# A change to a kernel

A Trainium2 kernel in raw Bass. Each change is traced through the code before it is run; then its result is given, and at the end why.

## The inputs

From the reference program:

~~~python
kernel_name = 'mk_adaln_d1_jaxref_r8_7af9f9'
~~~

The reference program's inputs, by name, type and shape:

~~~text
L0_attn_x: float32 [8, 512, 128]
L0_attn_ln_g: float32 [128]
L0_attn_ln_b: float32 [128]
L0_attn_W_qkv: float32 [128, 384]
L0_attn_b_qkv: float32 [384]
L0_attn_W_gate: float32 [128, 128]
L0_attn_b_gate: float32 [128]
L0_attn_W_proj: float32 [128, 128]
L0_attn_b_proj: float32 [128]
L0_ffn_w12: float32 [8, 512, 128]
L0_ffn_w3: float32 [8, 128, 256]
L0_ffn_gate_w: float32 [8, 128]
L0_c: float32 [8, 128]
L0_wmod: float32 [128, 768]
~~~

## The kernel

This version passes the check below. Parts that the changes do not touch are left out, as marked.

~~~python
import concourse.bass as bass
from concourse import mybir
from contextlib import ExitStack
import math
def adaln_block(nc, x, ln_g, ln_b, w_qkv, b_qkv, w_gate, b_gate, w_proj, b_proj, w12, w3, gate_w, c, wmod, out):
    fp32 = mybir.dt.float32
    f32r = mybir.dt.float32r
    ALU = mybir.AluOpType
    ACT = mybir.ActivationFunctionType
    AX = mybir.AxisListType
    B, T, D = x.shape
    NT = T // 128
    HEADS, DH = 16, D // 16
    E, H2, _ = w12.shape
    H = H2 // 2
    KH = H // 128
    EPS = 1e-5
    LN_EXP_SET = 6
    G_, LB_, BQ_, BK_, BV_, BG_, BP_, C_, GW_ = 0, 1, 2, 3, 4, 5, 6, 7, 7 + B
    NROWS = 7 + B + E
    SA, CA, GA, SB, CB, GB = range(6)
    M = E * KH
    DIFF = 11
    LINKS = 18
    FRONT_D = [[0], [1], [2, 3], [4], [5, 6], [7, 8], [9], [10, 11], [12], [13], [14], [15], [], [], [], []]
    LAG_J = 4
    LAG = 3
    RING = 4
    prob_dram = nc.dram_tensor("prob_scratch", (B, E, T), fp32).ap()
    ctx = ExitStack()
    with ctx:
        def sb(name, shape, dt=fp32):
            return ctx.enter_context(nc.sbuf_tensor(name, shape, dt))
        def sem(name):
            return ctx.enter_context(nc.semaphore(name))
        def two(name, shape, dt=fp32):
            return [sb(f"{name}{n}", shape, dt) for n in range(2)]
# ... lines 38 to 53 left out
        wqkv_g = sb("wqkv_g", [128, 3 * D])
        wgate_sb = sb("wgate_sb", [128, D])
        wproj_sb = sb("wproj_sb", [128, D])
        bias_qkv = sb("bias_qkv", [128, 3])
# ... lines 58 to 76 left out
        xn = two("xn", [128, NT, D])
        hT = two("hT", [128, T])
        sq = sb("sq", [128, T])
        expz = sb("expz", [128, T])
# ... lines 81 to 103 left out
        NW = 4
# ... lines 105 to 134 left out
        bank = [ctx.enter_context(nc.psum_tensor(f"bank{n}", [128, 512], fp32)) for n in range(8)]
        names = """x_first x_rest small_in wqkv_in wgate_in wproj_in wmod_in
            ident0 ident_ready consts selects cols_p cols_ready siluc modp setup_v biasp projp projj wsetup
            stats1_done meanvar1_done vareps1_done rstd1_done xn_done xnT_done hT_done hc_p z_p hc_done sg_done expz_done softplus_done shift_done
            sq_done var_p lnvar_done rstd2_done gm_p lngm_done invgm_done xh_done gate_done k_p v_p q_p
            tk_done uk_done k_done tq_done uq_done q_done vhi_done vlo_done ksum_done qk_done den_p lnden_done
            invden_done qn_done vrep_p kv_done kvsum_done qkvj_done y_p yT_done x2T_p x2_done
            cstats_done cmeanvar_done cvareps_done crstd_done cxn_done cxnT_done h2T_done h2hi_done h2lo_done
# ... lines 143 to 147 left out
        PRIMED = {"x2T_p", "x2_done", "outT_done", "outT_p",
                  "res_done"}
        def prime(eng, *names):
            for name in names:
                eng.sem_inc(s[name], 1)
        def wait(eng, name, count):
            if isinstance(count, int) and count <= 0:
                return
            eng.wait_ge(s[name], count + 1 if name in PRIMED else count)
        def pipelined(eng, step, lead=True):
            if lead:
                step(-1, 1, False, True, False)
            step(0, 0, True, True, False)
            with eng.Fori(1, B - 2, 2) as b:
                step(b, 1, True, True, True)
                step(b + 1, 0, True, True, True)
            step(B - 1, 1, True, False, True)
            step(B, 0, False, False, True)
        def lagged(b, p, i, lag, has_back, has_old, M=M):
            if i >= lag:
                return [(b, p, i - lag)] if has_back else []
            return [(b - 1, 1 - p, M + i - lag)] if has_old else []
        def lagged_j(b, p, j, lag, has_back, has_old):
            return lagged(b, p, j, lag, has_back, has_old, DH)
        def batch(buf, b):
            return buf[:, bass.ds(b * T, T)]
        def tiles(buf, b):
            return buf[:, bass.ds(b * NT, NT), :]
        def column(buf2d, b):
            return buf2d[:, bass.ds(b, 1)]
        @block.sync
        def _(sp):
# ... lines 180 to 184 left out
            sp.wait_ge(s["small_in"], 16 * 7)
            sp.dma_start(wgate_sb[:, :], w_gate).then_inc(s["wgate_in"], 16)
            sp.dma_start(wqkv_sb[:, :], w_qkv).then_inc(s["wqkv_in"], 16)
            sp.dma_start(x_all[:, 2 * NT:, :], x_t[:, 2 * NT:, :]).then_inc(s["x_rest"], 16)
            def load_expert(e, q):
                wait(sp, "w12T_p", e - 1)
                wait(sp, "w3T_p", e - 1)
                sp.dma_start(w12_nat[q][:, :, :], w12[bass.ds(e, 1)].rearrange("e (a p) d -> p (e a) d", p=128))\
                    .then_inc(s[f"w12_in{q}"], 16)
                sp.dma_start(w3_nat[q][:, :], w3[bass.ds(e, 1)].rearrange("e d h -> d (e h)"))\
                    .then_inc(s[f"w3_in{q}"], 16)
# ... lines 196 to 200 left out
            def spread(f):
                wait(sp, "probT_done", f + 1)
                sp.dma_start(prob_dram[bass.ds(f, 1)].rearrange("b e t -> (b e) t"), probT[:, :])\
                    .then_inc(s["prob_out"], 16)
                sp.wait_ge(s["prob_out"], 16 * (f + 1))
                sp.sem_inc(s["prob_passed"], 1)
                for e in range(E):
                    wait(sp, "pup_done", f * M + (e + 1 - RING) * KH)
                    sp.dma_start(batch(prob_row, e % RING),
                                 prob_dram[bass.ds(f, 1), e, :].to_broadcast([128, T])).then_inc(s[f"p_in{e % RING}"], 16)
            def store(b, p):
                wait(sp, "res_done", b + 1)
                sp.dma_start(out_t[:, bass.ds(b * NT, NT), :], out_sb[p]).then_inc(s["stored"], 16)
# ... lines 214 to 224 left out
        def _(pool):
# ... lines 226 to 247 left out
            def rstd_of(prefix, f, p):
                wait(pool, f"{prefix}meanvar_done", f + 1)
                wait(pool, f"{prefix}xn_done", f - 1)
                pool.tensor_tensor(vareps[p][:, :], meanvar[p][:, :, 1], eps_tiles[:, 0:NT], ALU.add)\
                    .then_inc(s[f"{prefix}vareps_done"], 1)
                wait(pool, f"{prefix}vareps_done", f + 1)
                pool.tensor_tensor(rstd[p][:, :], vareps[p][:, :], minus_half[:, 0:NT], ALU.pow)\
                    .then_inc(s[f"{prefix}rstd_done"], 1)
            pool.wait_ge(s["consts"], 4)
            def first_rstd_of(tokens, n):
                pool.wait_ge(s["meanvar1_done"], n)
                pool.tensor_tensor(first_vareps[:, tokens], first_meanvar[:, tokens, 1], eps_tiles[:, tokens], ALU.add)\
                    .then_inc(s["vareps1_done"], 1)
                pool.wait_ge(s["vareps1_done"], n)
                pool.tensor_tensor(first_rstd[:, tokens], first_vareps[:, tokens], minus_half[:, tokens], ALU.pow)\
                    .then_inc(s["rstd1_done"], 1)
            first_rstd_of(slice(0, 2 * NT), 1)
            def front_d(f, fp, i):
                if i == 1:
                    rstd_of("c", f, fp)
                if i == 11:
                    wait(pool, "route", f * LINKS + (DIFF + 1))
                    pool.tensor_tensor(ratio[:, :], euler[:, :], diff[:, :], ALU.pow).then_inc(s["ratio_done"], 1)
            def step_b(b, p, has_back, has_front, has_old):
                f, fp = b + 1, 1 - p
                for j in range(DH):
                    if j == 2 and has_back:
                        wait(pool, "ksum_done", b + 1)
                        wait(pool, "q_done", b + 1)
                        wait(pool, "den_p", b)
                        pool.tensor_tensor(qk[:, :], ksum[:, :], qT[p][:, :], ALU.mult).then_inc(s["qk_done"], 1)
                    if j == 4 and has_back:
                        wait(pool, "invden_done", b + 1)
                        pool.tensor_tensor(qn[p][:, :], qT[p][:, :], inv_den[:, :], ALU.mult)\
                            .then_inc(s["qn_done"], 1)
                    if j == 4 and has_front:
                        wait(pool, "rstd2_done", f + 1)
                        wait(pool, "q_p", f)
                        pool.tensor_tensor(xh[:, :], hc[:, :], rstd2[:, :], ALU.mult).then_inc(s["xh_done"], 1)
                    for pb, pp, pj in lagged_j(b, p, j, LAG_J, has_back, has_old):
                        wait(pool, "kvsum_done", pb * DH + (pj + 1))
                        wait(pool, "y_p", pb * DH + (pj + 1 - NW))
                        wait(pool, "qn_done", pb + 1)
                        pool.tensor_tensor(qkv_j[pj % NW][:, :], kvsum[pj % 2][:, :], qn[pp][:, :], ALU.mult)\
                            .then_inc(s["qkvj_done"], 1)
                    if j == 4 and has_front:
                        wait(pool, "invgm_done", f + 1)
                        wait(pool, "tq_done", f)
                        pool.tensor_tensor(gate[:, :], sg[:, :], inv_gm[:, :], ALU.mult).then_inc(s["gate_done"], 1)
                        if isinstance(f, int) and f == 0:
                            first_rstd_of(slice(2 * NT, B * NT), 2)
                    if not has_front:
                        for i in FRONT_D[j if has_back else DH + j]:
                            front_d(0, 0, i)
            pipelined(pool, step_b)
            def step_d(b, p, has_back, has_front, has_old):
                f, fp = b + 1, 1 - p
                for i in range(M):
                    for pb, pp, pi in lagged(b, p, i, LAG, has_back, has_old):
                        wait(pool, "silu_done", pb * M + (pi + 1))
                        wait(pool, "pup_done", pb * M + (pi + 1))
                        pool.tensor_tensor(act_h[pi % RING][:, :], act_h[pi % RING][:, :], pup[pi % 2][:, :], ALU.mult)\
                            .then_inc(s["hid_done"], 1)
                    if has_front:
                        front_d(f, fp, i)
            pipelined(pool, step_d, lead=False)
        @block.scalar
        def _(act):
            prime(act, "outT_done")
            act.dma_start(rows[G_:G_ + 1, :], ln_g.rearrange("(a d) -> a d", a=1)).then_inc(s["small_in"], 16)
            act.dma_start(rows[LB_:LB_ + 1, :], ln_b.rearrange("(a d) -> a d", a=1)).then_inc(s["small_in"], 16)
            act.dma_start(rows[BQ_:BQ_ + 3, :], b_qkv.rearrange("(a d) -> a d", a=3)).then_inc(s["small_in"], 16)
            act.dma_start(rows[BG_:BG_ + 1, :], b_gate.rearrange("(a d) -> a d", a=1)).then_inc(s["small_in"], 16)
            act.dma_start(rows[BP_:BP_ + 1, :], b_proj.rearrange("(a d) -> a d", a=1)).then_inc(s["small_in"], 16)
            act.dma_start(rows[C_:C_ + B, :], c).then_inc(s["small_in"], 16)
            act.dma_start(rows[GW_:GW_ + E, :], gate_w).then_inc(s["small_in"], 16)
            act.wait_ge(s["cols_ready"], 1)
            act.activation(silu_c[:, :], cols[:, C_:C_ + B], ACT.Silu).then_inc(s["siluc"], 1)
            act.wait_ge(s["projp"], 1)
            act.activation(proj_j[:, 0:DH // 2, :], bank[5][:, :].rearrange("p (b d) -> p b d", d=D), ACT.Copy)
            act.activation(proj_j[:, DH // 2:DH, :], bank[6][:, :].rearrange("p (b d) -> p b d", d=D), ACT.Copy)\
                .then_inc(s["projj"], 1)
            def prepare(e):
                wait(act, "w12T_p", e + 1)
                act.activation(w12_hi[:, bass.ds(e * H2, H2)], bank[3][:, :], ACT.Copy).then_inc(s["w12hi_done"], 1)
                wait(act, "w3T_p", e + 1)
                act.activation(w3_hi[:, bass.ds(e * H, H)], bank[4][:, 0:H], ACT.Copy)\
                    .then_inc(s["w3hi_done"], 1)
            def front_d(f, fp, i, to):
                if i == 5:
                    wait(act, "cxnT_done", f + 1)
                    wait(act, "h2lo_done", f - 1)
                    wait(act, "score_p", f - 1)
                    act.activation(hT[fp][:, :], to[:, :], ACT.Identity, bias=column(mod[:, SB, :], f),
                                   scale=column(mod[:, CB, :], f)).then_inc(s["h2T_done"], 1)
                if i == 8:
                    wait(act, "h2T_done", f + 1)
                    wait(act, "up_p", (f - 1) * M)
                    act.activation(h2_hi[fp][:, :], hT[fp][:, :], ACT.Copy).then_inc(s["h2hi_done"], 1)
                if i == 15:
                    wait(act, "probT_p", f + 1)
                    wait(act, "prob_out", 16 * f)
                    act.activation(probT[:, :], to[0:E, :], ACT.Copy).then_inc(s["probT_done"], 1)
            def step_b(b, p, has_back, has_front, has_old):
                f, fp = b + 1, 1 - p
                if has_front:
                    act.wait_ge(s["shift_done"], 1 if isinstance(f, int) and f < 2 else 2)
                    wait(act, "xnT_done", f - 1)
                    for t in range(NT):
                        last = act.activation(xn[fp][:, t, :], x_all[:, bass.ds(f * NT + t, 1), :], ACT.Identity,
                                              bias=column(first_shift, f * NT + t), scale=column(first_rstd, f * NT + t))
                    last.then_inc(s["xn_done"], 1)
                    act.wait_ge(s["wsetup"], 7)
                    wait(act, "xnT_done", f + 1)
                    wait(act, "z_p", f - 1)
                    act.activation(hT[fp][:, :], bank[0][:, :], ACT.Identity, bias=column(mod[:, SA, :], f),
                                   scale=column(mod[:, CA, :], f)).then_inc(s["hT_done"], 1)
                if has_front:
                    wait(act, "hc_p", f + 1)
                    wait(act, "xh_done", f)
                    act.activation(hc[:, :], bank[1][:, :], ACT.Copy).then_inc(s["hc_done"], 1)
                    wait(act, "var_p", f)
                    act.activation(sq[:, :], bank[1][:, :], ACT.Square).then_inc(s["sq_done"], 1)
                    if isinstance(f, int) and f == 0:
                        act.add_instruction(mybir.InstLoadActFuncSet(
                            name=nc.get_next_instruction_name(), act_func_set_id=LN_EXP_SET,
                            engine=mybir.EngineType.Activation))
                        act.wait_ge(s["setup_v"], 1)
                    wait(act, "z_p", f + 1)
                    act.activation(expz[:, :], bank[2][:, :], ACT.Exp, bias=minus_bg[:, :], scale=-1.0)\
                        .then_inc(s["expz_done"], 1)
                    wait(act, "expz_done", f + 1)
                    act.activation(expz[:, :], expz[:, :], ACT.Ln, bias=1.0).then_inc(s["softplus_done"], 1)
                if has_back:
                    wait(act, "den_p", b + 1)
                    act.activation(ln_den[:, :], bank[3][:, :], ACT.Ln, bias=eps_col[:, :]).then_inc(s["lnden_done"], 1)
                    wait(act, "lnden_done", b + 1)
                    wait(act, "qn_done", b)
                    act.activation(inv_den[:, :], ln_den[:, :], ACT.Exp, scale=-1.0).then_inc(s["invden_done"], 1)
                if has_front:
                    wait(act, "var_p", f + 1)
                    act.activation(ln_var[:, :], bank[1][:, :], ACT.Ln, bias=eps_col[:, :]).then_inc(s["lnvar_done"], 1)
                    wait(act, "softplus_done", f + 1)
                    wait(act, "gate_done", f)
                    act.activation(sg[:, :], expz[:, :], ACT.Exp, scale=-1.0).then_inc(s["sg_done"], 1)
                    wait(act, "lnvar_done", f + 1)
                    act.activation(rstd2[:, :], ln_var[:, :], ACT.Exp, scale=-0.5).then_inc(s["rstd2_done"], 1)
                if has_back:
                    prepare(b)
                if has_front:
                    wait(act, "gm_p", f + 1)
                    act.activation(ln_gm[:, :], bank[0][:, :], ACT.Ln, bias=eps_col[:, :]).then_inc(s["lngm_done"], 1)
                    wait(act, "lngm_done", f + 1)
                    act.activation(inv_gm[:, :], ln_gm[:, :], ACT.Exp, scale=-1.0).then_inc(s["invgm_done"], 1)
                if not has_front:
                    for i in range(6) if has_back else [M - 1]:
                        front_d(0, 0, i, bank[0])
                if has_old:
                    wait(act, "y_p", b * DH)
                    wait(act, "x2T_p", b - 1)
                    act.activation(yT[:, :], bank[7][:, :], ACT.Identity, bias=column(ga_bp, b - 1),
                                   scale=column(ga, b - 1)).then_inc(s["yT_done"], 1)
                if has_front:
                    wait(act, "v_p", f + 1)
                    wait(act, "vrep_p", f * DH - DH)
                    act.activation(v_hi[fp][:, :], bank[4][:, :], ACT.Identity, bias=bias_qkv[:, 2:3])\
                        .then_inc(s["vhi_done"], 1)
                if has_back and not has_front:
                    for i in range(6, M - 1):
                        front_d(0, 0, i, bank[0])
            pipelined(act, step_b)
            act.wait_ge(s["uk_done"], B)
            act.wait_ge(s["kv_done"], B * DH)
            act.wait_ge(s["vrep_p"], B * DH)
            def step_d(b, p, has_back, has_front, has_old):
                f, fp = b + 1, 1 - p
                for i in range(M):
                    for pb, pp, pi in lagged(b, p, i, LAG, has_back, has_old):
                        wait(act, "up_p", pb * M + (pi + 1))
                        wait(act, "hidlo_done", pb * M + (pi + 1 - RING))
                        act.activation(act_h[pi % RING][:, :], bank[pi % 2 * 2][:, :], ACT.Silu)\
                            .then_inc(s["silu_done"], 1)
                    for pb, pp, pi in lagged(b, p, i, LAG + 2, has_back, has_old):
                        wait(act, "hid_done", pb * M + (pi + 1))
                        wait(act, "down_p", pb * M + (pi + 1 - RING))
                        act.activation(hid_hi[pi % RING][:, :], act_h[pi % RING][:, :], ACT.Copy)\
                            .then_inc(s["hidhi_done"], 1)
                    if i == LAG + 4 and has_old:
                        wait(act, "down_p", b * M)
                        wait(act, "outT_p", b - 1)
                        act.activation(yT[:, :], bank[4 + (1 - p)][:, :], ACT.Copy, scale=column(gb, b - 1))\
                            .then_inc(s["outT_done"], 1)
                    if has_front:
                        front_d(f, fp, i, bank[6])
            pipelined(act, step_d, lead=False)
        @block.vector
        def _(dve):
            prime(dve, "x2_done", "res_done")
            def statistics(tokens):
                for t in tokens:
                    last = dve.bn_stats(first_stats[:, t, :], x_all[:, t, :])
                last.then_inc(s["stats1_done"], 1)
                dve.wait_ge(s["stats1_done"], 1 if tokens[0] == 0 else 2)
                for t in tokens:
                    last = dve.bn_aggr(first_meanvar[:, t, :], first_stats[:, t, :])
                last.then_inc(s["meanvar1_done"], 1)
            def shift(tokens, n):
                dve.wait_ge(s["rstd1_done"], n)
                dve.scalar_tensor_tensor(first_shift[:, tokens], first_meanvar[:, tokens, 0], -1.0,
                                         first_rstd[:, tokens], ALU.mult, ALU.mult).then_inc(s["shift_done"], 1)
            dve.wait_ge(s["x_first"], 16)
            statistics(range(0, 2 * NT))
            shift(slice(0, 2 * NT), 1)
            dve.memset(eps_col[:, :], EPS).then_inc(s["wsetup"], 1)
            dve.wait_ge(s["cols_p"], 1)
            dve.tensor_copy(cols[:, :], bank[0][:, 0:NROWS]).then_inc(s["cols_ready"], 1)
            dve.wait_ge(s["ident_ready"], 1)
            dve.tensor_scalar(centre[:, :], ident[:, :], -1.0 / D, 1.0, ALU.add, ALU.mult).then_inc(s["wsetup"], 1)
            dve.wait_ge(s["selects"], 4)
            dve.tensor_copy(sel_r[:, :, :], sel[:, :, :]).then_inc(s["wsetup"], 1)
            dve.tensor_copy(iota_e[:, :], iota_i[:, :]).then_inc(s["wsetup"], 1)
            dve.wait_ge(s["modp"], 1)
            dve.tensor_copy(mod[:, :, :], bank[1][:, 0:6 * B].rearrange("p (c b) -> p c b", b=B)).then_inc(s["wsetup"], 1)
            dve.wait_ge(s["wsetup"], 5)
            for ch in (CA, CB):
                dve.tensor_scalar(mod[:, ch, :], mod[:, ch, :], 1.0, None, ALU.add).then_inc(s["wsetup"], 1)
            dve.tensor_scalar(minus_bg[:, :], cols[:, BG_:BG_ + 1], -1.0, None, ALU.mult).then_inc(s["wsetup"], 1)
            g_raw = mod[:, GA:GB + 1:GB - GA, :]
            dve.tensor_scalar(g_sign[:, :, :], g_raw, 0.0, 2.0, ALU.is_ge, ALU.mult).then_inc(s["wsetup"], 1)
            dve.wait_ge(s["wsetup"], 9)
            dve.scalar_tensor_tensor(g_abs[:, :, :], g_sign[:, :, :], -1.0, g_raw, ALU.add, ALU.mult)\
                .then_inc(s["wsetup"], 1)
            dve.wait_ge(s["wsetup"], 10)
            dve.tensor_scalar(g_abs[:, :, :], g_abs[:, :, :], 0.25, None, ALU.max).then_inc(s["wsetup"], 1)
            dve.wait_ge(s["wsetup"], 11)
            dve.scalar_tensor_tensor(g_ab[:, :, :], g_sign[:, :, :], -1.0, g_abs[:, :, :], ALU.add, ALU.mult)\
                .then_inc(s["wsetup"], 1)
            dve.wait_ge(s["wsetup"], 12)
            dve.tensor_scalar(ga_bp[:, :], ga, cols[:, BP_:BP_ + 1], None, ALU.mult).then_inc(s["wsetup"], 1)
            dve.wait_ge(s["wqkv_in"], 16)
            dve.tensor_scalar(wqkv_g[:, :], wqkv_sb[:, :], cols[:, G_:G_ + 1], None, ALU.mult).then_inc(s["wsetup"], 1)
            dve.wait_ge(s["biasp"], 1)
            dve.tensor_tensor(bias_qkv[:, :], bank[4][:, 0:3], cols[:, BQ_:BQ_ + 3], ALU.add).then_inc(s["wsetup"], 1)
            dve.wait_ge(s["wsetup"], 15)
            dve.memset(stats[0][:, :, :], 0.0).then_inc(s["setup_v"], 1)
            dve.wait_ge(s["setup_v"], 1)
            def batch_stats(prefix, f, fp):
                for t in range(NT):
                    last = dve.bn_stats(stats[fp][:, t, :], x_all[:, bass.ds(f * NT + t, 1), :])
                last.then_inc(s[f"{prefix}stats_done"], 1)
                wait(dve, f"{prefix}stats_done", f + 1)
                wait(dve, f"{prefix}vareps_done", f - 1)
                dve.memset(spare[:, :], 0.0)
                for t in range(NT):
                    last = dve.bn_aggr(meanvar[fp][:, t, :], stats[fp][:, t, :])
                last.then_inc(s[f"{prefix}meanvar_done"], 1)
            def normalise(b, p, meanvar, rstd):
                for t in range(NT):
                    last = dve.tensor_scalar(xn[p][:, t, :], x_all[:, bass.ds(b * NT + t, 1), :],
                                             meanvar[:, t, 0:1], rstd[:, t:t + 1], ALU.subtract, ALU.mult)
                return last
            def prepare(e):
                w, w3 = bass.ds(e * H2, H2), bass.ds(e * H, H)
                wait(dve, "w12hi_done", e + 1)
                dve.tensor_tensor(w12_lo[:, w], bank[3][:, :], w12_hi[:, w].bitcast(fp32), ALU.subtract)\
                    .then_inc(s["w12lo_done"], 1)
                wait(dve, "w3hi_done", e + 1)
                dve.tensor_tensor(w3_lo[:, w3], bank[4][:, 0:H], w3_hi[:, w3].bitcast(fp32), ALU.subtract)\
                    .then_inc(s["w3lo_done"], 1)
            full = [128, NT, E]
            each = iota_e[:, :].unsqueeze(1).to_broadcast(full)
            def wide(t):
                return t[:, :].unsqueeze(2).to_broadcast(full)
            def route(f, first, ops):
                for n, op in enumerate(ops):
                    wait(dve, "route", f * LINKS + (first + n))
                    if first + n == DIFF + 1:
                        wait(dve, "ratio_done", f + 1)
                    op().then_inc(s["route"], 1)
            def first_max(scores, best, index, onehot):
                return [lambda: dve.tensor_reduce(best[:, :], scores[:, :, :], AX.X, ALU.max),
                        lambda: dve.tensor_tensor(rank[:, :, :], scores[:, :, :], wide(best), ALU.is_lt),
                        lambda: dve.scalar_tensor_tensor(rank[:, :, :], rank[:, :, :], float(E), each, ALU.mult,
                                                         ALU.add),
                        lambda: dve.tensor_reduce(index[:, :], rank[:, :, :], AX.X, ALU.min),
                        lambda: dve.tensor_tensor(onehot[:, :, :], each, wide(index), ALU.is_equal)]
# ... lines 534 to 544 left out
            def front_d(f, fp, i, to):
# ... lines 546 to 551 left out
                if i == 12:
                    wait(dve, "h2hi_done", f + 1)
                    wait(dve, "up_p", (f - 1) * M)
                    dve.tensor_tensor(h2_lo[fp][:, :], hT[fp][:, :], h2_hi[fp][:, :].bitcast(fp32),
                                      ALU.subtract).then_inc(s["h2lo_done"], 1)
                if i == 7:
# ... lines 558 to 565 left out
            def step_b(b, p, has_back, has_front, has_old):
                f, fp = b + 1, 1 - p
                for j in range(DH):
# ... lines 569 to 579 left out
                    if j == 0 and has_back:
                        wait(dve, "q_p", b + 1)
                        dve.scalar_tensor_tensor(tq[:, :], bank[2][:, :], bias_qkv[:, 0:1], gate[:, :],
                                                 ALU.add, ALU.mult).then_inc(s["tq_done"], 1)
                        wait(dve, "k_done", b + 1)
                        wait(dve, "qk_done", b)
                        dve.tensor_tensor_scan(ksum[:, :], kT[p][:, :], kT[p][:, :], 0.0, ALU.add, ALU.bypass)\
                            .then_inc(s["ksum_done"], 1)
                    if j == 1 and has_back:
                        wait(dve, "tq_done", b + 1)
                        dve.scalar_tensor_tensor(uq[:, :], tq[:, :], 0.0, tq[:, :], ALU.max, ALU.mult)\
                            .then_inc(s["uq_done"], 1)
# ... lines 592 to 608 left out
                        dve.scalar_tensor_tensor(v_lo[fp][:, :], bank[4][:, :], bias_qkv[:, 2:3],
                                                 v_hi[fp][:, :].bitcast(fp32), ALU.add, ALU.subtract)\
                            .then_inc(s["vlo_done"], 1)
                        wait(dve, "uk_done", f + 1)
                        dve.tensor_scalar(kT[fp][:, :], uk[:, :], EPS, None, ALU.add).then_inc(s["k_done"], 1)
                    if j == 7 and has_old:
                        wait(dve, "x2T_p", b)
                        dve.tensor_tensor(tiles(x_all, b - 1), bank[1][:, :].rearrange("p (n d) -> p n d", d=D),
                                          tiles(x_all, b - 1), ALU.add).then_inc(s["x2_done"], 1)
                    if not has_front:
                        for i in FRONT_D[j if has_back else DH + j]:
                            front_d(0, 0, i, bank[0])
            pipelined(dve, step_b)
            wait(dve, "x2_done", B)
            dve.sem_inc(s["stored"], 16)
            wait(dve, "q_done", B)
            wait(dve, "qkvj_done", B * DH)
            def step_d(b, p, has_back, has_front, has_old):
                f, fp = b + 1, 1 - p
                for i in range(M):
                    for pb, pp, pi in lagged(b, p, i, LAG, has_back, has_old):
                        e = pi // KH
                        wait(dve, "up_p", pb * M + (pi + 1))
                        wait(dve, f"p_in{e % RING}", pb * 32 + 16 * (e // RING + 1))
                        wait(dve, "hid_done", pb * M + (pi + 1 - 2))
                        dve.tensor_tensor(pup[pi % 2][:, :], bank[pi % 2 * 2 + 1][:, :], batch(prob_row, e % RING),
                                          ALU.mult).then_inc(s["pup_done"], 1)
                    for pb, pp, pi in lagged(b, p, i, LAG + 3, has_back, has_old):
                        wait(dve, "hidhi_done", pb * M + (pi + 1))
                        wait(dve, "down_p", pb * M + (pi + 1 - 2))
                        dve.tensor_tensor(hid_lo[pi % 2][:, :], act_h[pi % RING][:, :],
                                          hid_hi[pi % RING][:, :].bitcast(fp32), ALU.subtract)\
                            .then_inc(s["hidlo_done"], 1)
                    if has_front:
                        front_d(f, fp, i, bank[6])
                    if i == LAG + 7 and has_old:
                        wait(dve, "outT_p", b)
                        dve.wait_ge(s["stored"], 16 * b)
                        dve.tensor_tensor(out_sb[1 - p], bank[7][:, :].rearrange("p (n d) -> p n d", d=D),
                                          tiles(x_all, b - 1), ALU.add).then_inc(s["res_done"], 1)
            pipelined(dve, step_d, lead=False)
        @block.tensor
        def _(pe):
            prime(pe, "x2T_p", "outT_p")
            pe.wait_ge(s["selects"], 1)
            pe.wait_ge(s["wproj_in"], 16)
            for j in range(DH):
                last = pe.matmul(bank[5 + j // 4][:, j % 4 * D:(j % 4 + 1) * D], sel[:, j, :], wproj_sb[:, :],
                                 start=True, stop=True)
            last.then_inc(s["projp"], 1)
            pe.wait_ge(s["small_in"], 16 * 7)
            pe.wait_ge(s["ident_ready"], 1)
            pe.transpose(bank[0][:, 0:NROWS], rows[:, :], ident[0:NROWS, 0:NROWS]).then_inc(s["cols_p"], 1)
            pe.wait_ge(s["siluc"], 1)
            pe.wait_ge(s["wmod_in"], 16)
            for ch in range(6):
                last = pe.matmul(bank[1][:, ch * B:(ch + 1) * B], wmod_sb[:, ch * D:(ch + 1) * D], silu_c[:, :],
                                 start=True, stop=True)
            last.then_inc(s["modp"], 1)
            def transposes(prefix, b, p, to):
                wait(pe, f"{prefix}xn_done", b + 1)
                for t in range(NT):
                    last = pe.transpose(to[:, t * 128:(t + 1) * 128], xn[p][:, t, :], ident[:, :])
                last.then_inc(s[f"{prefix}xnT_done"], 1)
            def v_columns(b, p, j):
                pe.wait_ge(s["projj"], 1)
                wait(pe, "vlo_done", b + 1)
                wait(pe, "kv_done", b * DH + (j + 1 - 2))
                pe.matmul(bank[5 + j % 2][:, :], sel_r[:, j, :], v_hi[p][:, :], start=True, stop=False)
                pe.matmul(bank[5 + j % 2][:, :], sel_r[:, j, :], v_lo[p][:, :], start=False, stop=True)\
                    .then_inc(s["vrep_p"], 1)
            def project(b, j):
                wait(pe, "qkvj_done", b * DH + (j + 1))
                if j == 0:
                    wait(pe, "yT_done", b)
                pe.matmul(bank[7][:, :], proj_j[:, j, :], qkv_j[j % NW][:, :], start=(j == 0), stop=(j == DH - 1))\
                    .then_inc(s["y_p"], 1)
            def prepare(e, q):
                wait(pe, f"w12_in{q}", 8 * (e - q) + 16)
                for a in range(H2 // 128):
                    last = pe.transpose(bank[3][:, a * 128:(a + 1) * 128], w12_nat[q][:, a, :], ident[:, :])
                last.then_inc(s["w12T_p"], 1)
                wait(pe, f"w3_in{q}", 8 * (e - q) + 16)
                for k in range(KH):
                    last = pe.transpose(bank[4][:, k * 128:(k + 1) * 128], w3_nat[q][:, k * 128:(k + 1) * 128],
                                        ident[:, :])
                last.then_inc(s["w3T_p"], 1)
            def front_d(f, fp, i, to):
                if i == 4:
                    wait(pe, "probT_done", f)
                    transposes("c", f, fp, to)
                if i == 6:
                    wait(pe, "h2T_done", f + 1)
                    for t in range(NT):
                        last = pe.matmul(to[:, t * E:(t + 1) * E], hT[fp][:, t * 128:(t + 1) * 128],
                                         cols[:, GW_:GW_ + E], start=True, stop=True)
                    last.then_inc(s["score_p"], 1)
                if i == 15:
                    wait(pe, "route", (f + 1) * LINKS)
                    for t in range(NT):
                        last = pe.transpose(to[0:E, t * 128:(t + 1) * 128], prob[:, t, :], ident[:, :])
                    last.then_inc(s["probT_p"], 1)
            def step_b(b, p, has_back, has_front, has_old):
                f, fp = b + 1, 1 - p
                for j in range(DH):
                    for pb, pp, pj in lagged_j(b, p, j, LAG_J - 1, has_back, has_old):
                        v_columns(pb, pp, pj)
                    if j == 1 and has_front:
                        wait(pe, "lngm_done", f)
                        transposes("", f, fp, bank[0])
                    if j == 3 and has_back:
                        wait(pe, "qk_done", b + 1)
                        wait(pe, "tk_done", b + 1)
                        pe.matmul(bank[3][:, :], headsum[:, :], qk[:, :], start=True, stop=True)\
                            .then_inc(s["den_p"], 1)
                    if j == 2 and has_front:
                        wait(pe, "hT_done", f + 1)
                        wait(pe, "x2_done", b - 1)
                        pe.matmul(bank[1][:, :], centre[:, :], hT[fp][:, :], start=True, stop=True)\
                            .then_inc(s["hc_p"], 1)
                        if isinstance(f, int) and f == 0:
                            pe.wait_ge(s["wqkv_in"], 16)
                            pe.wait_ge(s["cols_ready"], 1)
                            for ch in range(3):
                                last = pe.matmul(bank[4][:, ch:ch + 1], wqkv_sb[:, ch * D:(ch + 1) * D],
                                                 cols[:, LB_:LB_ + 1], start=True, stop=True)
                            last.then_inc(s["biasp"], 1)
                        pe.wait_ge(s["wgate_in"], 16)
                        wait(pe, "tq_done", f)
                        pe.matmul(bank[2][:, :], wgate_sb[:, :], hT[fp][:, :], start=True, stop=True)\
                            .then_inc(s["z_p"], 1)
                    if j == 4 and has_back:
                        wait(pe, "lnden_done", b + 1)
                        wait(pe, "vlo_done", b + 1)
                        prepare(b, p)
                    if j == 3 and has_front:
                        wait(pe, "sq_done", f + 1)
                        pe.matmul(bank[1][:, :], mean_w[:, :], sq[:, :], start=True, stop=True)\
                            .then_inc(s["var_p"], 1)
                    if j == 4 and has_front:
                        wait(pe, "sg_done", f + 1)
                        pe.matmul(bank[0][:, :], mean_w[:, :], sg[:, :], start=True, stop=True)\
                            .then_inc(s["gm_p"], 1)
                    if j == 5 and has_front:
                        wait(pe, "xh_done", f + 1)
                        wait(pe, "w12lo_done", f)
                        pe.matmul(bank[3][:, :], wqkv_g[:, D:2 * D], xh[:, :], start=True, stop=True)\
                            .then_inc(s["k_p"], 1)
                        wait(pe, "w3lo_done", f)
                        pe.matmul(bank[4][:, :], wqkv_g[:, 2 * D:3 * D], xh[:, :], start=True, stop=True)\
                            .then_inc(s["v_p"], 1)
                    if j == 6 and has_front:
                        pe.matmul(bank[2][:, :], wqkv_g[:, 0:D], xh[:, :], start=True, stop=True)\
                            .then_inc(s["q_p"], 1)
                    if j == 6 and has_old:
                        wait(pe, "yT_done", b)
                        if has_front:
                            wait(pe, "lnvar_done", f + 1)
                        for t in range(NT):
                            last = pe.transpose(bank[1][:, t * 128:(t + 1) * 128], yT[:, t * 128:(t + 1) * 128],
                                                ident[:, :])
                        last.then_inc(s["x2T_p"], 1)
                    for pb, pp, pj in lagged_j(b, p, j, LAG_J + 2, has_back, has_old):
                        project(pb, pj)
                    if not has_front:
                        if has_back and j == 0:
                            wait(pe, "lngm_done", B)
                        for i in FRONT_D[j if has_back else DH + j]:
                            front_d(0, 0, i, bank[0])
            pipelined(pe, step_b)
            wait(pe, "lnden_done", B)
            wait(pe, "x2_done", B)
            wait(pe, "tk_done", B)
            wait(pe, "tq_done", B)
            wait(pe, "kv_done", B * DH)
            wait(pe, "yT_done", B)
            wait(pe, "vlo_done", B)
            def step_d(b, p, has_back, has_front, has_old):
                f, fp = b + 1, 1 - p
                for i in range(M):
                    for pb, pp, pi in lagged(b, p, i, LAG, has_back, has_old):
                        e, k = pi // KH, pi % KH
                        if pi == 0:
                            wait(pe, "probT_done", pb + 1)
                            wait(pe, "w12lo_done", E)
                            wait(pe, "w3lo_done", E)
                            wait(pe, "h2lo_done", pb + 1)
                        wait(pe, "silu_done", pb * M + (pi + 1 - 2))
                        wait(pe, "pup_done", pb * M + (pi + 1 - 2))
                        for half in range(2):
                            w = slice(e * H2 + half * H + k * 128, e * H2 + half * H + (k + 1) * 128)
                            o = bank[pi % 2 * 2 + half][:, :]
                            pe.matmul(o, w12_hi[:, w], h2_hi[pp][:, :], start=True, stop=False)
                            pe.matmul(o, w12_hi[:, w], h2_lo[pp][:, :], start=False, stop=False)
                            last = pe.matmul(o, w12_lo[:, w], h2_hi[pp][:, :], start=False, stop=True)
                        last.then_inc(s["up_p"], 1)
                    for pb, pp, pi in lagged(b, p, i, LAG + 4, has_back, has_old):
                        wait(pe, "hidlo_done", pb * M + (pi + 1))
                        if pi == 0:
                            wait(pe, "outT_done", pb - 1)
                        o = bank[4 + pp][:, :]
                        w = slice(pi * 128, (pi + 1) * 128)
                        pe.matmul(o, w3_hi[:, w], hid_hi[pi % RING][:, :], start=(pi == 0), stop=False)
                        pe.matmul(o, w3_lo[:, w], hid_hi[pi % RING][:, :], start=False, stop=False)
                        pe.matmul(o, w3_hi[:, w], hid_lo[pi % 2][:, :], start=False, stop=(pi == M - 1))\
                            .then_inc(s["down_p"], 1)
                    if i == LAG + 6 and has_old:
                        wait(pe, "outT_done", b)
                        wait(pe, "res_done", b - 1)
                        for t in range(NT):
                            last = pe.transpose(bank[7][:, t * 128:(t + 1) * 128], yT[:, t * 128:(t + 1) * 128],
                                                ident[:, :])
                        last.then_inc(s["outT_p"], 1)
                    if has_front:
                        front_d(f, fp, i, bank[6])
            pipelined(pe, step_d, lead=False)
_INS = ['L0_attn_x', 'L0_attn_ln_g', 'L0_attn_ln_b', 'L0_attn_W_qkv', 'L0_attn_b_qkv', 'L0_attn_W_gate', 'L0_attn_b_gate',
        'L0_attn_W_proj', 'L0_attn_b_proj', 'L0_ffn_w12', 'L0_ffn_w3', 'L0_ffn_gate_w', 'L0_c', 'L0_wmod']
_OUTS = [((8, 512, 128), 'float32')]
def kernel(**inputs):
    import numpy as _np
    import concourse.bacc as _bacc
    from concourse import mybir as _mybir
    from concourse.bass_utils import run_bass_kernel_spmd as _run
    nc = _bacc.Bacc("TRN2", target_bir_lowering=False, num_devices=1)
    arrays, args = {}, []
    for name in _INS:
        a = _np.ascontiguousarray(inputs[name])
        if a.dtype.kind in "iu":
            a = a.astype(_np.int64)
        arrays[f"in_{name}_dram"] = a
        args.append(nc.dram_tensor(f"in_{name}_dram", a.shape, _mybir.dt.from_np(a.dtype), kind="ExternalInput").ap())
    for i, (shape, dtype) in enumerate(_OUTS):
        dt = _mybir.dt.from_np(_np.dtype(dtype))
        args.append(nc.dram_tensor(f"out_{i}_dram", shape, dt, kind="ExternalOutput").ap())
    adaln_block(nc, *args)
    r = _run(nc, [arrays], core_ids=[0])
    got = tuple(r.results[0][f"out_{i}_dram"] for i in range(len(_OUTS)))
    return got[0]
~~~

## The check

Each version is built for the chip and then run in the instruction-level simulator with its race detector on. The run must end, and the outputs must be finite and agree with the reference within bounds. A version can fail by a data race, a semaphore race, a deadlock, NaN or inf, wrong values, a read of memory that it has not written, or a refusal by the build. The simulator fills memory that was never written with NaN and refuses most reads of bytes that still belong to an earlier tile.

## Change 1, to the kernel above

~~~diff
--- before.py
+++ after.py
@@ -372,7 +372,7 @@
                         act.add_instruction(mybir.InstLoadActFuncSet(
                             name=nc.get_next_instruction_name(), act_func_set_id=LN_EXP_SET,
                             engine=mybir.EngineType.Activation))
-                        act.wait_ge(s["setup_v"], 1)
+                        act.wait_ge(s["wsetup"], 8)
                     wait(act, "z_p", f + 1)
                     act.activation(expz[:, :], bank[2][:, :], ACT.Exp, bias=minus_bg[:, :], scale=-1.0)\
                         .then_inc(s["expz_done"], 1)
@@ -408,6 +408,7 @@
                     act.activation(yT[:, :], bank[7][:, :], ACT.Identity, bias=column(ga_bp, b - 1),
                                    scale=column(ga, b - 1)).then_inc(s["yT_done"], 1)
                 if has_front:
+                    act.wait_ge(s["setup_v"], 1)
                     wait(act, "v_p", f + 1)
                     wait(act, "vrep_p", f * DH - DH)
                     act.activation(v_hi[fp][:, :], bank[4][:, :], ACT.Identity, bias=bias_qkv[:, 2:3])\
@@ -726,6 +727,10 @@
                         wait(pe, "x2_done", b - 1)
                         pe.matmul(bank[1][:, :], centre[:, :], hT[fp][:, :], start=True, stop=True)\
                             .then_inc(s["hc_p"], 1)
+                        pe.wait_ge(s["wgate_in"], 16)
+                        wait(pe, "tq_done", f)
+                        pe.matmul(bank[2][:, :], wgate_sb[:, :], hT[fp][:, :], start=True, stop=True)\
+                            .then_inc(s["z_p"], 1)
                         if isinstance(f, int) and f == 0:
                             pe.wait_ge(s["wqkv_in"], 16)
                             pe.wait_ge(s["cols_ready"], 1)
@@ -733,10 +738,6 @@
                                 last = pe.matmul(bank[4][:, ch:ch + 1], wqkv_sb[:, ch * D:(ch + 1) * D],
                                                  cols[:, LB_:LB_ + 1], start=True, stop=True)
                             last.then_inc(s["biasp"], 1)
-                        pe.wait_ge(s["wgate_in"], 16)
-                        wait(pe, "tq_done", f)
-                        pe.matmul(bank[2][:, :], wgate_sb[:, :], hT[fp][:, :], start=True, stop=True)\
-                            .then_inc(s["z_p"], 1)
                     if j == 4 and has_back:
                         wait(pe, "lnden_done", b + 1)
                         wait(pe, "vlo_done", b + 1)
@@ -750,6 +751,7 @@
                         pe.matmul(bank[0][:, :], mean_w[:, :], sg[:, :], start=True, stop=True)\
                             .then_inc(s["gm_p"], 1)
                     if j == 5 and has_front:
+                        pe.wait_ge(s["setup_v"], 1)
                         wait(pe, "xh_done", f + 1)
                         wait(pe, "w12lo_done", f)
                         pe.matmul(bank[3][:, :], wqkv_g[:, D:2 * D], xh[:, :], start=True, stop=True)\
~~~

### Trace

1. The hunks in order.
 - ACT, f == 0, before Exp: the wait on `setup_v` >= 1 becomes `wsetup` >= 8.
 - ACT, before the `v_hi` activation: adds a wait on `setup_v` >= 1.
 - PE, j == 2: the z matmul (bank 2, `wgate_in`, `tq_done`, `z_p`) now comes before the f == 0 bias matmuls (bank 4, `biasp`).
 - The same block is removed after them.
 - PE, j == 5: adds `setup_v` >= 1 before the k and v matmuls (banks 3 and 4).

2. Does `wsetup` >= 8 mean `minus_bg` is written? The DVE increments are eps_col 1, centre 2, sel_r 3, iota_e 4, mod 5, CA 6, CB 7, minus_bg 8, g_sign 9, g_abs 10, max 11, g_ab 12, ga_bp 13, wqkv_g 14 and bias_qkv 15. The kernel's own waits at 5, 9, 10, 11, 12 and 15 fit this count, so no other engine contributes. The Trainium skill states that VectorE is strict FIFO, and the increments ride on the instructions themselves. The eighth is `dve.tensor_scalar(minus_bg...)`, exactly the bias Exp reads. All increments come from one engine, so no foreign increment can meet the wait.

3. What else did the old ACT wait cover between Exp and `v_hi` at f = 0? Ln of expz takes the immediate 1.0. ln_var and ln_gm use `eps_col`, increment 1. sg, rstd2 and inv_gm take only ACT's own results and immediates. The den and prepare blocks need has_back, which is false at b = -1. `v_hi` reads `bias_qkv[:, 2:3]`, increment 15; DVE waits for 15 before the memset that raises `setup_v`, and ACT's new wait precedes the read. Closed.

4. yT sits above the new ACT wait in step_b and reads `ga_bp` and `ga`. Could it run unguarded? has_old is first true at b = 1, in the Fori. step(-1) and step(0) have has_front and already passed `setup_v` >= 1. Increments 12 and 13 precede that value. Closed.

5. PE formerly inherited setup completion through ACT: expz, sg, rstd2, xh. At j == 5 it reads `wqkv_g[:, D:2 * D]`, increment 14. Without ACT's old wait, `xh_done` = 1 would not imply 14. The added `pe.wait_ge(s["setup_v"], 1)` does, and the q matmul at j == 6 follows on the same queue.

6. Bank 4: PE writes columns 0:3 at j == 2, and DVE reads `bank[4][:, 0:3]` for bias_qkv. PE rewrites the whole bank at j == 5. Can this overlap DVE's read? `setup_v` comes after DVE's `wsetup` >= 15, which needs that read complete. PE's wait stands before the write. No collision.

7. Other banks with ACT running earlier: DVE's bank 0 read precedes `cols_ready`, which ACT awaited before `siluc`, which PE awaited. DVE's bank 1 read is increment 5, below ACT's `wsetup` 7 before `hT_done`, which PE awaits for hc. During late setup DVE touches only bank 4, while ACT reads banks 0, 1 and 2. The var and gm matmuls use banks 1 and 0; sq, `lnvar_done` and `sg_done` keep their waits.

8. Does the z move open anything? `wgate_sb` is guarded by `wgate_in` 16, `hT[0]` by `hT_done` 1, and `tq_done` at f = 0 is skipped. No printed bank 2 access comes earlier. For f = 1, a middle 4 and the last 7, the f == 0 block is absent, so PE order is still hc, z with `tq_done` >= f. `hT` reuse at f = 2 waits `z_p` >= 1, which still follows hc in PE order. The bias matmuls read wqkv_sb and cols under their own waits.

9. Is there a deadlock? DVE reaches 8 from `modp` and setup inputs, without biasp. ACT then needs `z_p`, whose `wgate_in` load SP issues after `small_in`. PE issues z, then bias after `wqkv_in`. DVE needs `biasp`, issued at j == 2, to raise `setup_v`; PE first waits on that at j == 5. The j == 3 var and j == 4 gm need only ACT work that no longer awaits `setup_v`. No cycle. Later trips find `setup_v` already at 1.

10. Pool operands: xh reads hc and rstd2, and gate reads sg and inv_gm, all ACT outputs. No late setup constant was inherited there. The second `first_rstd_of` waits `meanvar1_done` 2, raised by DVE in left-out step_b lines after its setup; ACT needs nothing from it before `v_hi` at f = 0. Buffer declarations are partly left out, so aliases there are not judged.

11. Forecast: no fault found. The riskiest access is PE reading `wqkv_g` and overwriting bank 4 at j == 5 on the first trip, closed by `pe.wait_ge(s["setup_v"], 1)`. ACT's `bias_qkv` read is closed by its own added wait. Remaining doubt is in the omitted lines.

Verdict before the run: it passes the check (chance of passing: 92 in 100).

### Result

The version passed the check.

## Why change 1 passed

A near version failed with a data race:

~~~text
RaceCondition: Single-core race (core 0)
READ(wqkv_g) without proper synchronization with prior op WRITE(wqkv_g) which is DVE instruction #32, but this READ is only synchronized with DVE instructions through #26.
Prior Instruction I-1889 : DVE TensorScalarPtr wait:S[s_wqkv_in]>=16 out=[dt.float32@wqkv_g_set:[[384, 128], [1, 384]]] in=[dt.float32@wqkv_sb_set:[[384, 128], [1, 384]], dt.float32@cols_set:[[23, 128], [1, 1]]] op0=AluOpType.mult reverse0=False op1=AluOpType.bypass reverse1=False apply_transpose=False is_tensor_scalar_addr=False is_scalar_tensor_tensor=False is_tensor_tensor_scan=False negate_second_output=False  update:S[s_wsetup]++1
[cut]
~~~

From that version to this one:

~~~diff
--- before.py
+++ after.py
@@ -752,4 +752,5 @@
                             .then_inc(s["gm_p"], 1)
                     if j == 5 and has_front:
+                        pe.wait_ge(s["setup_v"], 1)
                         wait(pe, "xh_done", f + 1)
                         wait(pe, "w12lo_done", f)
~~~

The easiest place to break is the first trip's `j == 5` block on PE. `pe.matmul(bank[3][:, :], wqkv_g[:, D:2 * D], ...)` reads DVE's fourteenth `wsetup` increment, while ACT, through which PE used to inherit setup, now waits only for `act.wait_ge(s["wsetup"], 8)`.

The near version lacks `pe.wait_ge(s["setup_v"], 1)` there. Its message gives the write of `wqkv_g` as DVE #32, with the read synchronised only through #26. Counting back from increment 14 at #32 puts increment 8, `minus_bg`, at #26: exactly what ACT's weaker wait passes on through `rstd2_done` and `xh_done`. The message does not print the reading instruction; it is likely the k matmul, the first printed read of `wqkv_g`.

The added wait follows `dve.wait_ge(s["wsetup"], 15)` and the memset, so it covers increment 14. It also orders DVE's read of `bank[4][:, 0:3]` before PE rewrites that bank; a failure on that pair was not run. ACT's `bias_qkv` read has its own `setup_v` wait. No cycle forms, since `biasp` is issued at `j == 2`, ahead of PE's wait. The deciding rule, that a read of what another engine wrote needs a wait chain reaching its writer, comes from the code and the message.

On a chip. No chip run of this version is shown, and a pass in the simulator leaves that open.

The trace in hindsight. The forecast was right. Step 5 decided it: it named `wqkv_g`, increment 14, and the lost inheritance through ACT, and the near version's message shows the same gap. Recounted: `minus_bg` is increment 8, `wqkv_g` 14, `bias_qkv` 15, and the distance from 8 to 14 equals that from #26 to #32. Steps 3, 6 and 9 also hold against the printed lines. Step 2's claim that only DVE raises `wsetup` is inferred from the waits, with some setup lines left out; step 4 takes `ga`, whose definition is not printed, as covered by increment 12; step 10 leans on left-out step_b lines. The pass settles, for the simulator, the left-out lines and the aliases that step 10 left unjudged.

To carry over. When a wait on one engine is weakened to an earlier setup count, list every operand and PSUM bank that this engine guarded only through that wait, or other engines only through its later semaphores, and check that each is still covered by a wait or a wait chain that reaches a sufficient count before its first use.
